# A change to a kernel

A Trainium2 kernel in raw Bass. Each change is traced through the code before it is run; then its result is given, and at the end why.

## The inputs

From the reference program:

~~~python
kernel_name = 'mk_seq_postln_d4_jaxref_r8_19e0b3'
~~~

The reference program's inputs, by name, type and shape:

~~~text
L0_attn_x: float32 [16, 256, 128]
L0_attn_Wq: float32 [6, 128, 128]
L0_attn_bq: float32 [6, 128]
L0_attn_Wk: float32 [6, 128, 128]
L0_attn_bk: float32 [6, 128]
L0_attn_Wv: float32 [6, 128, 128]
L0_attn_bv: float32 [6, 128]
L0_attn_Wo: float32 [6, 128, 128]
L0_attn_bo: float32 [6, 128]
L0_attn_W1: float32 [6, 128, 512]
L0_attn_b1: float32 [6, 512]
L0_attn_W2: float32 [6, 512, 128]
L0_attn_b2: float32 [6, 128]
L0_attn_ln1_g: float32 [6, 128]
L0_attn_ln1_b: float32 [6, 128]
L0_attn_ln2_g: float32 [6, 128]
L0_attn_ln2_b: float32 [6, 128]
L0_attn_lnf_g: float32 [128]
L0_attn_lnf_b: float32 [128]
L0_ffn_shared_w1: float32 [512, 128]
L0_ffn_shared_w2: float32 [128, 512]
L0_ffn_experts_w1: float32 [8, 512, 128]
L0_ffn_experts_w2: float32 [8, 128, 512]
L0_ffn_gate_w: float32 [8, 128]
L1_attn_p20_decay_log: float32 [64]
L1_attn_p20_theta: float32 [64]
L1_attn_ctrl_W: float32 [128, 544]
L1_attn_ctrl_b: float32 [544]
L1_attn_p20c_W: float32 [128, 384]
L1_attn_qconv_w: float32 [128, 4]
L1_attn_kconv_w: float32 [128, 4]
L1_attn_vconv_w: float32 [128, 4]
L1_attn_mnorm_scale: float32 [8]
L1_attn_vnorm_scale: float32 [128]
L1_attn_ramp_logit: float32 [128]
L1_attn_out_W: float32 [256, 128]
L1_attn_out_b: float32 [128]
L1_ffn_w_gate: float32 [352, 128]
L1_ffn_w_up: float32 [352, 128]
L1_ffn_w_down: float32 [128, 352]
L2_attn_Wq: float32 [128, 128]
L2_attn_bq: float32 [128]
L2_attn_Wk: float32 [128, 32]
L2_attn_bk: float32 [32]
L2_attn_Wv: float32 [128, 32]
L2_attn_bv: float32 [32]
L2_attn_Wc: float32 [32, 64]
L2_attn_We: float32 [64, 32]
L2_attn_Wo: float32 [128, 128]
L2_attn_bo: float32 [128]
L2_attn_gamma: float32 [128]
L2_attn_beta: float32 [128]
L2_ffn_w1_w: float32 [512, 128]
L2_ffn_w1_s: float32 [512]
L2_ffn_w2_w: float32 [512, 128]
L2_ffn_w2_s: float32 [512]
L2_ffn_h1_w: float32 [512, 512]
L2_ffn_h1_s: float32 [512]
L2_ffn_h2_w: float32 [512, 512]
L2_ffn_h2_s: float32 [512]
L2_ffn_w3_w: float32 [128, 512]
L2_ffn_w3_s: float32 [128]
L3_attn_Wq: float32 [128, 128]
L3_attn_Wk: float32 [128, 128]
L3_attn_Wv: float32 [128, 128]
L3_attn_Wo: float32 [128, 128]
L3_ffn_w_freq_real: float32 [128, 128]
L3_ffn_w_freq_imag: float32 [128, 128]
L3_ffn_bias: float32 [128]
~~~

## The kernel

This version passes the check below. Parts that the changes do not touch are left out, as marked.

~~~python
from contextlib import ExitStack
import numpy as np
import concourse.bass as bass
from concourse import mybir
ALU = mybir.AluOpType
ACT = mybir.ActivationFunctionType
AX_X = mybir.AxisListType.X
F32 = mybir.dt.float32
BF16 = mybir.dt.bfloat16
U32 = mybir.dt.uint32
P = 128
SEQS, S, D = 16, 256, 128
TOKENS = SEQS * S
GROUP = 512
GROUPS = TOKENS // GROUP
TILES = GROUP // P
ds = bass.ds
# ... lines 18 to 20 left out
def norm_vector(c, dve, nth, rows, rows_ready):
    norm_statistics(c, dve, nth, rows, rows_ready)
    norm_apply(c, dve, nth, rows)
# ... lines 24 to 26 left out
        last = nc_v(c).bn_stats(c.stats[:, t, :], rows[:, t, :])
# ... lines 28 to 31 left out
        last = nc_v(c).bn_aggr(c.meanvar[:, t, :], c.stats[:, t, :])
# ... lines 33 to 38 left out
        last = nc_v(c).tensor_scalar(c.normed[:, t, :], rows[:, t, :], c.meanvar[:, t, 0:1], c.rstd[:, t:t + 1],
                                     ALU.subtract, ALU.mult)
# ... lines 41 to 43 left out
def norm_pool(c, pool, nth):
    pool.wait_ge(c.s_vareps, nth + 1)
    c.nc.gpsimd.tensor_tensor(c.rstd[:], c.vareps[:], c.minus_half[:], ALU.pow).then_inc(c.s_rstd, 1)
def norm_tensor(c, pe, nth):
    pe.wait_ge(c.s_done, nth + 1)
    pe.wait_ge(c.s_normed, nth + 1)
    for t in range(TILES):
        last = c.nc.tensor.transpose(c.turned[:, t * P:(t + 1) * P], c.normed[:, t, :], c.ident[:])
    last.then_inc(c.s_turned, 1)
def norm_scalar(c, act, nth, at, gain=None, bias=None):
    act.wait_ge(c.s_turned, nth + 1)
    if gain is None:
        c.nc.scalar.activation(c.H[:, at], c.turned[:], ACT.Copy).then_inc(c.s_done, 1)
    else:
        c.nc.scalar.activation(c.H[:, at], c.turned[:], ACT.Identity, bias=bias, scale=gain).then_inc(c.s_done, 1)
def fetch_group(c, pool, nth, i):
    pool.wait_ge(c.s_done, nth + 1)
    c.nc.gpsimd.tensor_copy(c.cur[:], c.H[:, ds(i * GROUP, GROUP)]).then_inc(c.s_cur, 1)
# ... lines 62 to 68 left out
def fft_mix(c, base):
    nc = c.nc
    with ExitStack() as ctx:
        def sem(n): return c.sem(n)
        W = load_stage(c, ctx, "s8")
        freq_t = ctx.enter_context(nc.sbuf_tensor("freq_t", [P, 2, P], F32))
        mix = ctx.enter_context(nc.sbuf_tensor("mix", [P, P], F32))
        s_a, s_at, s_m, s_mix, s_rows = sem("fft_a_ready"), sem("fft_at_ready"), sem("fft_m_ready"), sem("fft_mix_ready"), sem("fft_rows_ready")
        bank = c.bank
# ... lines 78 to 101 left out
                    last = nc.tensor.matmul(bank[4][:, t * P:(t + 1) * P], c.ones[0:1, 0:P], W["bias"][0:1], start=False, stop=True)
# ... lines 103 to 105 left out
        def _(dve):
# ... lines 107 to 111 left out
            rows = bank[4][:].rearrange("p (t d) -> p t d", t=TILES)
# ... lines 113 to 119 left out
HEADS, HD, HT = 16, 8, 4
VW = HD + 1
SEQ_G = GROUP // S
# ... lines 123 to 125 left out
class AttentionSems:
    def __init__(self, sem):
        self.s_proj, self.s_qev, self.s_kev = sem("proj_ready"), sem("q_moved"), sem("k_moved")
        self.s_vp, self.s_v = sem("vproj_ready"), sem("v_moved")
        self.s_p1, self.s_mx = sem("scores_ready"), sem("max_taken")
        self.s_negmax, self.s_negpad, self.s_expneg = sem("negmax_ready"), sem("negpad_ready"), sem("expneg_ready")
        self.s_nm, self.s_qaug = sem("negmax_turned"), sem("q_augmented")
        self.s_p2, self.s_e = sem("scores_t_ready"), sem("exp_ready")
        self.s_ot, self.s_o = sem("sums_moved"), sem("sums_turned")
        self.s_pv, self.s_u = sem("pv_ready"), sem("masked_sum_ready")
        self.s_num0, self.s_num, self.s_rec, self.s_att = sem("masked_scaled"), sem("num_ready"), sem("rec_ready"), sem("att_ready")
        self.s_att_t, self.s_att_tm = sem("att_turned"), sem("att_t_moved")
        self.s_rows = sem("rows_ready")
class Attention:
    def __init__(self, c, ctx, tag, causal):
        nc = c.nc
        def sb(n, shape, dt=F32): return ctx.enter_context(nc.sbuf_tensor(tag + n, shape, dt))
        self.c, self.causal = c, causal
        self.q = sb("q", [P, HT, GROUP])
        self.k = sb("k", [P, HT, 4, GROUP])
        self.v = sb("v", [P, TILES, HEADS, 32])
        self.o_t = sb("o_t", [P, HT, S])
        self.mx = sb("mx", [P, JT, HEADS])
        self.negmax = sb("negmax", [P, JT, HEADS])
        self.negpad = sb("negpad", [P, JT, HEADS, 32])
        self.expneg = sb("expneg", [P, JT, HEADS])
        self.e = sb("e", [P, 2, JT, 4, S])
        self.num = sb("num", [P, JT * HEADS, VW])
        self.rec = sb("rec", [P, JT * HEADS])
        self.att = sb("att", [P, TILES, D])
        self.att_t = sb("att_t", [P, GROUP])
        self.sems = c.attention_sems
        b = c.bank
        self.p1 = [b[0], b[1]]
        self.p2 = [c.psum[:, 1024:2048].rearrange("p (t q) -> p t q", t=HT), b[4].rearrange("p (t q) -> p t q", t=HT)]
        self.misc, self.o = b[5], b[6]
        self.both = c.psum[:, 3072:4096]
# ... lines 163 to 169 left out
        c, nc, W = self.c, self.c.nc, self.masks
# ... lines 171 to 196 left out
        c, nc, W = self.c, self.c.nc, self.masks
# ... lines 198 to 318 left out
    def core_scalar(self, act, n):
        nc = self.c.nc
        for s in range(SEQ_G):
# ... lines 322 to 333 left out
            nc.scalar.activation(self.o_t[:].rearrange("p t q -> p (t q)"), self.both, ACT.Copy).then_inc(self.sems.s_ot, 1)
    def rows_tensor(self, pe, n, wo, bias=None):
# ... lines 336 to 343 left out
        last.then_inc(self.sems.s_rows, 1)
    def rows_scalar(self, act, n):
        act.wait_ge(self.sems.s_att_t, n + 1)
        self.c.nc.scalar.activation(self.att_t[:], self.misc, ACT.Copy).then_inc(self.sems.s_att_tm, 1)
def init_attention(c, A, pool, s_init, s_zero):
    c.nc.gpsimd.memset(A.v[:], 0.0).then_inc(s_zero, 1)
    pool.wait_ge(s_zero, 1)
    c.nc.gpsimd.memset(A.v[:].rearrange("p t h v -> p (t h) v")[:, :, 0:1], 1.0)
    c.nc.gpsimd.memset(A.negpad[:], 0.0).then_inc(s_init, 1)
def rope_attention(c, base):
    nc = c.nc
    with ExitStack() as ctx:
        def sem(n): return c.sem("rope_" + n)
        W = load_stage(c, ctx, "s7")
        A = Attention(c, ctx, "rope_", causal=True)
        neg = ctx.enter_context(nc.sbuf_tensor("rope_neg", [P, 2, JT, 2, S], BF16))
        A.masks = {"negq": neg[:, 0], "negk": neg[:, 1], "floor": W["floor"]}
# ... lines 361 to 372 left out
        def _(pool):
            init_attention(c, A, pool, s_init, sem("values_zeroed"))
# ... lines 375 to 378 left out
        def _(pe):
            W.wait(pe)
            pe.wait_ge(s_init, 2)
            with pe.Fori(0, GROUPS) as i:
                pe.wait_ge(c.s_cur, i + (base + 1))
                for w in range(2):
                    for T in range(HT):
                        m = w * HT + T
                        if m >= 1:
                            pe.wait_ge((A.sems.s_qev, A.sems.s_kev)[(m - 1) // HT], (i + n0) * HT + ((m - 1) % HT + 1))
                        wt = W["wqk"].rearrange("p (w x t n) -> p w x t n", w=2, x=2, t=HT)
                        nc.tensor.matmul(A.o, wt[:, w, 0, T], c.cur[:], start=True, stop=True)
                        nc.tensor.matmul(A.misc, wt[:, w, 1, T], c.cur[:], start=True, stop=True).then_inc(A.sems.s_proj, 1)
                pe.wait_ge(A.sems.s_kev, (i + n0) * HT + HT)
                for t in range(TILES):
                    last = nc.tensor.matmul(A.o[:, t * P:(t + 1) * P], c.cur[:, t * P:(t + 1) * P], W["wv"], start=True, stop=True)
                last.then_inc(A.sems.s_vp, 1)
# ... lines 396 to 399 left out
        def _(dve):
# ... lines 401 to 403 left out
            rows = A.o.rearrange("p (t d) -> p t d", t=TILES)
            with dve.Fori(0, GROUPS) as i:
                for w in range(2):
                    for T in range(HT):
                        m = w * HT + T
                        dve.wait_ge(A.sems.s_proj, (i + n0) * (2 * HT) + (m + 1))
                        rot = W["rot"].rearrange("p (w x n) -> p w x n", w=2, x=2)
                        nc.vector.tensor_tensor(t1[:], A.o, rot[:, w, 0], ALU.mult).then_inc(s_straight, 1)
                        nc.vector.tensor_tensor(t2[:], A.misc, rot[:, w, 1], ALU.mult).then_inc(s_swapped, 1)
                        dve.wait_ge(s_straight, i * (2 * HT) + (m + 1))
                        dve.wait_ge(s_swapped, i * (2 * HT) + (m + 1))
                        if w == 0:
                            nc.vector.tensor_tensor(A.q[:, T], t1[:], t2[:], ALU.add).then_inc(A.sems.s_qev, 1)
                        else:
# ... lines 418 to 420 left out
                            for g in range(4):
                                last = nc.vector.tensor_scalar(A.k[:, T, g], t3[:], W["heads"][:, g:g + 1], None, ALU.mult)
                            last.then_inc(A.sems.s_kev, 1)
                        dve.wait_ge((A.sems.s_qev, A.sems.s_kev)[w], (i + n0) * HT + (T + 1))
                dve.wait_ge(A.sems.s_vp, i + (n0 + 1))
                nc.vector.tensor_copy(A.v[:].rearrange("p t h v -> p (t h) v")[:, :, 1:VW],
                                      A.o.rearrange("p (h d) -> p h d", d=HD)).then_inc(A.sems.s_v, 1)
                A.core_vector(dve, i + n0)
                norm_vector(c, dve, i + base, rows, (A.sems.s_rows, i + (n0 + 1)))
        @block.scalar
        def _(act):
            with act.Fori(0, GROUPS) as i:
                A.core_scalar(act, i + n0)
                A.rows_scalar(act, i + n0)
                norm_scalar(c, act, i + base, ds(i * GROUP, GROUP))
    return base + GROUPS
LAYERS = 6
# ... lines 438 to 443 left out
SLOTS = 4
def _bit_rows():
    bits = ((np.arange(S)[None, :] >> np.arange(BITS)[:, None]) & 1).astype(np.float32)
    q = np.tile(bits * -FAR, (1, HEADS))
    k = np.concatenate([np.tile(bits, (1, HEADS)), -np.ones((3, HEADS * S), np.float32)])
# ... lines 449 to 460 stand in the diff
        self.s_turned, self.s_done = sem(tag + "turned_ready"), sem(tag + "group_done")
    def move(self, act, n, bank):
        act.wait_ge(self.s_rows, n + 1)
        self.c.nc.scalar.activation(self.rows[:].rearrange("p t d -> p (t d)"), bank, ACT.Copy).then_inc(self.s_moved, 1)
    def statistics(self, dve, n):
        V = self.c.nc.vector
        dve.wait_ge(self.s_moved, n + 1)
        for t in range(TILES):
            last = V.bn_stats(self.stats[:, t, :], self.rows[:, t, :])
        last.then_inc(self.s_stats, 1)
        dve.wait_ge(self.s_stats, n + 1)
        V.memset(self.c.scratch[:], 0.0)
        for t in range(TILES):
            last = V.bn_aggr(self.meanvar[:, t, :], self.stats[:, t, :])
        last.then_inc(self.s_meanvar, 1)
        dve.wait_ge(self.s_meanvar, n + 1)
        V.tensor_scalar(self.vareps[:], self.meanvar[:, :, 1], 1e-5, None, ALU.add).then_inc(self.s_vareps, 1)
    def root(self, pool, n):
        pool.wait_ge(self.s_vareps, n + 1)
        self.c.nc.gpsimd.tensor_tensor(self.rstd[:], self.vareps[:], self.c.minus_half[:], ALU.pow).then_inc(self.s_rstd, 1)
    def apply(self, dve, n):
        dve.wait_ge(self.s_rstd, n + 1)
        for t in range(TILES):
            last = self.c.nc.vector.tensor_scalar(self.normed[:, t, :], self.rows[:, t, :], self.meanvar[:, t, 0:1],
                                                  self.rstd[:, t:t + 1], ALU.subtract, ALU.mult)
        last.then_inc(self.s_normed, 1)
    def turn(self, pe, n, bank):
        pe.wait_ge(self.s_normed, n + 1)
        for t in range(TILES):
            last = self.c.nc.tensor.transpose(bank[:, t * P:(t + 1) * P], self.normed[:, t, :], self.c.ident)
        last.then_inc(self.s_turned, 1)
    def back(self, act, n, bank, at, gain, bias):
        act.wait_ge(self.s_turned, n + 1)
        self.c.nc.scalar.activation(self.c.H[:, at], bank, ACT.Identity, bias=bias, scale=gain).then_inc(self.s_done, 1)
def encoder(c, base):
    nc = c.nc
    with ExitStack() as ctx:
        own = []
        def sem(n):
            own.append(nc.alloc_semaphore(name="enc_" + n))
            return own[-1]
        def sb(n, shape, dt=F32): return ctx.enter_context(nc.sbuf_tensor("enc_" + n, shape, dt))
        W = load_stage(c, ctx, "s1")
        LQ, LR = load_stage(c, ctx, "layerq0"), load_stage(c, ctx, "layerr0")
        qs, ks = sb("qs", [P, SLOTS, HEADS, S], BF16), sb("ks", [P, SLOTS, HEADS, S], BF16)
# ... lines 506 to 518 left out
        att, att_t = sb("att", [P, TILES, D]), sb("att_t", [P, GROUP])
        held = sb("held", [P, 2, 2, GROUP])
        hidden = sb("hidden", [P, 2, 4, GROUP])
        N1, N2 = Chain(c, sb, sem, "n1_"), Chain(c, sb, sem, "n2_")
# ... lines 523 to 529 left out
        s_fallen, s_u, s_masked = sem("fallen_ready"), sem("masked_sum_ready"), sem("masked_scaled")
        s_p2, s_e, s_pv = sem("scores_t_ready"), sem("exp_ready"), sem("pv_ready")
        s_ot, s_o, s_num, s_rec, s_att = sem("sums_moved"), sem("sums_turned"), sem("num_ready"), sem("rec_ready"), sem("att_ready")
# ... lines 533 to 539 stand in the diff
        p2 = [c.psum[:, 1024:2048].rearrange("p (g q) -> p g q", g=4), bank[4].rearrange("p (g q) -> p g q", g=4)]
# ... lines 541 to 546 stand in the diff
        def at(layer, per, k, nxt=0):
            return layer * per + (nxt * per + k)
        ctx.callback(nc.all_engine_barrier)
        ctx.callback(nc.clear_and_free_semaphores, own)
        def load(eng, layer, nxt, u):
            g, slot = u // SEQ_G, u % SLOTS
            eng.wait_ge(s_stored[g % 2], at(layer, 512, 128 * (g // 2 + 1), nxt))
            for b in range(3):
                rows = slice(3 * HD * b, 3 * HD * (b + 1))
                eng.dma_start(qs[rows, slot].rearrange("p h q -> p (h q)"),
                             c.params["q_pieces"][g, u % 2].rearrange("a (d h) c -> (a d) (h c)", h=HEADS)).then_inc(s_loaded[slot], 16)
                eng.dma_start(ks[rows, slot].rearrange("p h q -> p (h q)"),
# ... lines 559 to 561 left out
        def _(sp):
# ... lines 563 to 565 left out
            for slot in range(SLOTS):
                rows = lambda a: a[:].bitcast(mybir.dt.uint16)[:, slot].rearrange("p h q -> p (h q)")
                sp.dma_start(rows(qs)[PIECES:KEYED], c.params["q_bits"]).then_inc(s_rows_in, 16)
                sp.dma_start(rows(ks)[PIECES:SCORED], c.params["k_bits"]).then_inc(s_rows_in, 16)
# ... lines 570 to 592 left out
            def attend(layer, last):
# ... lines 594 to 598 left out
                if not last:
                    sp.dma_start(LQ.sb[:], c.params["layerq"][1:][ds(layer, 1)].rearrange("l p w -> p (l w)")).then_inc(LQ.sem, 16)
                    first(layer, 1)
                    sp.wait_ge(N2.s_done, at(layer, GROUPS, 2 * GROUPS))
                    sp.dma_start(LR.sb[:], c.params["layerr"][1:][ds(layer, 1)].rearrange("l p w -> p (l w)")).then_inc(LR.sem, 16)
# ... lines 604 to 607 left out
            sp.wait_ge(s_pv, LAYERS * SEQS * HT)
            sp.dma_start(x0, c.x_t).then_inc(s_x0, 16)
        @block.gpsimd
        def _(pool):
            G = nc.gpsimd
            none = no[:].broadcast_to([P, GROUP])
            nought = no[:].unsqueeze(2).broadcast_to([P, JT, HEADS])
            def cut_pieces(layer, nxt, g, w):
# ... lines 616 to 618 left out
                G.tensor_tensor(mid, rest[:, w], none, ALU.add).then_inc(s_mid, 1)
                pool.wait_ge(s_mid, n + 1)
                G.tensor_tensor(low, rest[:, w], mid, ALU.subtract).then_inc(s_low, 1)
            def cut_maxima(layer, nxt, u):
# ... lines 623 to 628 left out
                G.tensor_tensor(piece(0), full(top[:, u % 2]), nought, ALU.add).then_inc(s_cut0, 1)
                pool.wait_ge(s_cut0, n + 1)
                G.tensor_tensor(full(left[:]), full(top[:, u % 2]), piece(0), ALU.subtract).then_inc(s_left0, 1)
                pool.wait_ge(s_left0, n + 1)
                G.tensor_tensor(piece(1), full(left[:]), nought, ALU.add).then_inc(s_cut1, 1)
                pool.wait_ge(s_cut1, n + 1)
                G.tensor_tensor(piece(2), full(left[:]), piece(1), ALU.subtract).then_inc(s_cut2, 1)
            def hold(layer, half, g):
                if half == 0:
                    pool.wait_ge(LR.sem, at(layer, 16, 16))
                    pool.wait_ge(N2.s_done, at(layer, GROUPS, g + 1))
                else:
                    pool.wait_ge(N1.s_done, at(layer, GROUPS, g + 1))
                if g >= 2:
                    pool.wait_ge((N1, N2)[half].s_rows, at(layer, GROUPS, g - 1))
                bias = (LR["bo"], LR["b2"])[half]
                G.tensor_tensor(held[:, half, g % 2], c.H[:, grp(g)], bias.broadcast_to([P, GROUP]), ALU.add).then_inc(s_held[half], 1)
# ... lines 646 to 649 left out
            G.memset(no[:], 0.0)
            G.memset(cut[:], 0.0)
            G.memset(v[:], 0.0).then_inc(s_zero, 1)
            pool.wait_ge(s_zero, 1)
# ... lines 654 to 659 stand in the diff
                    if u + 1 < SEQS:
                        cut_maxima(layer, 0, u + 1)
# ... lines 662 to 667 left out
                    elif m:
                        N1.root(pool, at(layer, GROUPS, m - 1))
                hold(layer, 0, GROUPS - 1)
                hold(layer, 1, 0)
                for g in range(GROUPS):
                    if g:
                        N2.root(pool, at(layer, GROUPS, g - 1))
                    if g == 1:
                        N1.root(pool, at(layer, GROUPS, GROUPS - 1))
                    if g == 3 and not last:
                        first(layer, 1)
                    if g + 1 < GROUPS:
# ... lines 680 to 699 stand in the diff
            def project(layer, nxt, g, w, b):
                pe.wait_ge(LQ.sem, at(layer, 16, 16, nxt))
                pe.wait_ge(N2.s_done, at(layer, GROUPS, g + 1, nxt))
                T_.matmul(b, LQ[("wq", "wk")[w]], c.H[:, grp(g)], start=True, stop=True).then_inc(s_proj, 1)
            def project_v(layer, nxt, g, b):
                for t in range(TILES):
                    a = g * GROUP + t * P
                    last = T_.matmul(b[:, t * P:(t + 1) * P], c.H[:, a:a + P], LQ["wv"], start=True, stop=True)
                last.then_inc(s_vp, 1)
            def fill(layer, nxt, u, f):
# ... lines 710 to 719 left out
                for i in range(2 + 2 * j):
                    h = (2 * f, 4 * (f - 8))[j] + i
                    kw = (S, P)[j]
                    last = T_.matmul(p1[f % 2][:, i * kw:(i + 1) * kw], qs[0:KEYED, slot, h, j * P:(j + 1) * P], ks[0:KEYED, slot, h, 0:kw],
# ... lines 724 to 770 left out
            def att_rows(layer, g, b):
                pe.wait_ge(s_att_tm, at(layer, GROUPS, g + 1))
                pe.wait_ge(s_held[0], at(layer, GROUPS, g + 1))
                for t in range(TILES):
                    sl = slice(t * P, (t + 1) * P)
                    T_.matmul(b[:, sl], att_t[:, sl], LR["wo"], start=True, stop=False)
                    last = T_.matmul(b[:, sl], held[:, 0, g % 2, sl], c.ident, start=False, stop=True)
                last.then_inc(N1.s_rows, 1)
            def up(layer, g):
                pe.wait_ge(N1.s_done, at(layer, GROUPS, g + 1))
                for f in range(4):
# ... lines 782 to 787 left out
                    T_.matmul(up_bank[f], LR["w1"][:, f * P:(f + 1) * P], c.H[:, grp(g)], start=True, stop=True).then_inc(s_h, 1)
            def down(layer, g):
                pe.wait_ge(s_held[1], at(layer, GROUPS, g + 1))
                if g:
                    pe.wait_ge(N2.s_moved, at(layer, GROUPS, g))
                else:
                    pe.wait_ge(s_num, at(layer, 32, 32))
                for t in range(TILES):
                    sl = slice(t * P, (t + 1) * P)
                    T_.matmul(down_bank[:, sl], held[:, 1, g % 2, sl], c.ident, start=True, stop=False)
                    for f in range(4):
                        if t == 0:
# ... lines 800 to 805 stand in the diff
                    m, odd = u // 2, u % 2
                    for T in range(HT):
                        fills = (lambda k: fill(layer, 0, u + 2, 3 * T + k)) if u + 2 < SEQS else (lambda k: None)
# ... lines 809 to 812 left out
                        if T == 0 and not odd and m + 2 < GROUPS:
                            if m >= 2:
                                pe.wait_ge(N1.s_done, at(layer, GROUPS, m - 1))
# ... lines 816 to 821 left out
                        if T == 1 and odd:
                            if m + 1 < GROUPS:
                                pe.wait_ge(s_v, at(layer, GROUPS, m + 2))
                            else:
                                pe.wait_ge(N1.s_moved, at(layer, GROUPS, m))
# ... lines 827 to 841 left out
                        if T == 0 and not odd:
                            if m + 2 < GROUPS:
                                pe.wait_ge(s_rest, at(layer, 2 * GROUPS, 2 * (m + 2) + 1))
                            else:
                                pe.wait_ge(N1.s_done, at(layer, GROUPS, m - 1))
                            masked_sum(layer, u)
                        if T == 0 and odd and m + 1 < GROUPS:
                            if m:
                                pe.wait_ge(N1.s_moved, at(layer, GROUPS, m))
# ... lines 851 to 866 left out
                for g in range(GROUPS):
# ... lines 868 to 873 left out
                    if g == 3 and not last_layer:
                        pe.wait_ge(N1.s_done, at(layer, GROUPS, GROUPS))
                        for w in range(2):
                            project(layer, 1, 0, w, bank[w])
                    if g == 4 and not last_layer:
                        pe.wait_ge(s_rest, at(layer, 2 * GROUPS, 3, 1))
                        project_v(layer, 1, 0, bank[0])
                    if g == 5 and not last_layer:
                        for f in range(3, 6):
                            fill(layer, 1, 0, f)
                    if g == 6 and not last_layer:
                        for f in range(9, 12):
                            fill(layer, 1, 0, f)
                    if g == 7 and not last_layer:
                        for f in range(3, 6):
                            fill(layer, 1, 1, f)
                        pe.wait_ge(N2.s_done, at(layer, GROUPS, GROUPS + 6))
                        turn_max(layer, 1, 0)
                    down(layer, g)
                    if g:
                        if g == 1:
                            pe.wait_ge(N1.s_done, at(layer, GROUPS, GROUPS - 1))
                        elif g == 7 and not last_layer:
                            pe.wait_ge(s_nmm, at(layer, SEQS, 1, 1))
                        else:
                            pe.wait_ge(N2.s_done, at(layer, GROUPS, GROUPS + g - 1))
                        N2.turn(pe, at(layer, GROUPS, g - 1), misc)
                    if g == 2:
                        pe.wait_ge(s_att_tm, at(layer, GROUPS, GROUPS))
                        N1.turn(pe, at(layer, GROUPS, GROUPS - 1), bank[0])
                    if g == 3 and not last_layer:
# ... lines 905 to 910 stand in the diff
                            fill(layer, 1, u, f)
                if not last_layer:
                    for f in range(9, 12):
# ... lines 914 to 919 stand in the diff
            for g in range(2):
                for w in range(2):
# ... lines 922 to 928 left out
                    fill(0, 0, u, f)
            turn_max(0, 0, 0)
# ... lines 931 to 943 stand in the diff
            def rest_of(layer, nxt, g, w, b):
                n = at(layer, 2 * GROUPS, 2 * g + w, nxt)
# ... lines 946 to 950 left out
            def move_v(layer, nxt, g, b):
                dve.wait_ge(s_vp, at(layer, GROUPS, g + 1, nxt))
                s = SEQ_G * g % SLOTS
                for i in range(SEQ_G):
                    bias = LQ["bv"].rearrange("p (h d) -> p h d", d=HD).unsqueeze(1).broadcast_to([P, JT, HEADS, HD])
                    last = V.tensor_tensor(v[:, s + i, :, :, 1:VW], b[:, i * S:(i + 1) * S].rearrange("p (c h d) -> p c h d", c=JT, d=HD), bias, ALU.add)
# ... lines 957 to 972 left out
            def normalise(layer, u, half):
# ... lines 974 to 983 left out
                if u % 2 == 0 and u and half == 0:
                    dve.wait_ge(s_att_t, at(layer, GROUPS, u // 2))
# ... lines 986 to 991 stand in the diff
                    for T in range(HT):
                        red = (lambda k: reduce(layer, 0, u + 2, 3 * T + k)) if u + 2 < SEQS else (lambda k: None)
# ... lines 994 to 1004 left out
                        if T == 1 and odd and m:
                            N1.statistics(dve, at(layer, GROUPS, m - 1))
                        if T == 1 and u:
                            normalise(layer, u - 1, 1)
                        if T == 2 and odd and m:
                            N1.apply(dve, at(layer, GROUPS, m - 1))
# ... lines 1011 to 1013 left out
                for g in range(1, GROUPS + 1):
                    n = at(layer, GROUPS, g - 1)
                    go_on = not last
                    if g > 1:
                        dve.wait_ge(N2.s_turned, n)
                    N2.statistics(dve, n)
                    if g == 1:
                        N1.statistics(dve, at(layer, GROUPS, GROUPS - 1))
# ... lines 1022 to 1030 left out
                    N2.apply(dve, n)
                    if g == 1:
                        N1.apply(dve, at(layer, GROUPS, GROUPS - 1))
                    if g == 3 and go_on:
                        for w in range(2):
                            rest_of(layer, 1, 1, w, bank[w])
                    if 4 <= g < GROUPS and go_on:
# ... lines 1038 to 1043 stand in the diff
            dve.wait_ge(s_init, 1)
            for g in range(2):
                for w in range(2):
                    rest_of(0, 0, g, w, bank[w])
            move_v(0, 0, 0, bank[0])
            for u in range(2):
                for f in range(FILLS):
                    reduce(0, 0, u, f)
# ... lines 1052 to 1060 stand in the diff
            def high(layer, nxt, g, w, b):
                act.wait_ge(s_proj, at(layer, 2 * GROUPS, 2 * g + w + 1, nxt))
                if g >= 2:
                    act.wait_ge(s_stored[g % 2], at(layer, 512, 128 * (g // 2), nxt))
                A.activation(pieces[:, g % 2, w, 0], b, ACT.Identity, bias=LQ[("bq", "bk")[w]]).then_inc(s_high, 1)
            def move_max(layer, nxt, u):
                act.wait_ge(s_nm, at(layer, SEQS, u + 1, nxt))
                A.activation(turned_max[:], misc[0:3 * HEADS, 0:S], ACT.Copy).then_inc(s_nmm, 1)
            def fall(layer, nxt, u):
                act.wait_ge(s_top, at(layer, SEQS, u + 1, nxt))
                A.activation(fallen[:, u % 2], top[:, u % 2], ACT.Exp, scale=-HD ** -0.5).then_inc(s_fallen, 1)
            def expo(layer, u, T):
                if 4 * u + T >= 2:
                    act.wait_ge(s_pv, at(layer, SEQS * HT, 4 * u + T - 1))
                for ch in range(JT):
                    act.wait_ge(s_p2, at(layer, 128, 8 * u + 2 * T + ch + 1))
                    A.activation(e_of(T, ch), p2[ch], ACT.Exp, scale=HD ** -0.5).then_inc(s_e, 1)
            def move_sums(layer, u, half):
                act.wait_ge(s_pv, at(layer, SEQS * HT, 4 * u + 2 * half + 2))
                A.activation(o_t[:, 2 * half:2 * half + 2].rearrange("p t q -> p (t q)"), bank[6 + half], ACT.Copy).then_inc(s_ot, 1)
            def move_att(layer, g, b):
                act.wait_ge(s_att_t, at(layer, GROUPS, g + 1))
                A.activation(att_t[:], b, ACT.Copy).then_inc(s_att_tm, 1)
            def gelu(layer, g):
                if g >= 2:
                    act.wait_ge(N2.s_rows, at(layer, GROUPS, g - 1))
                for f in range(4):
                    act.wait_ge(s_h, at(layer, 4 * GROUPS, 4 * g + f + 1))
                    A.activation(hidden[:, g % 2, f], up_bank[f], ACT.Gelu, bias=LR["b1"][:, f:f + 1]).then_inc(s_g, 1)
            def back1(layer, g, b):
# ... lines 1091 to 1096 stand in the diff
                    m, odd = u // 2, u % 2
                    for T in range(HT):
# ... lines 1099 to 1103 left out
                        if T == 0 and odd and m:
                            N1.move(act, at(layer, GROUPS, m - 1), misc)
# ... lines 1106 to 1120 left out
                for g in range(GROUPS):
# ... lines 1122 to 1125 left out
                    if g == 1:
                        N1.move(act, at(layer, GROUPS, GROUPS - 1), bank[1])
# ... lines 1128 to 1133 left out
                    if g:
                        act.wait_ge(N2.s_normed, at(layer, GROUPS, g))
# ... lines 1136 to 1147 stand in the diff
                for w in range(2):
                    high(0, 0, g, w, bank[w])
            fall(0, 0, 0)
            move_max(0, 0, 0)
# ... lines 1152 to 1162 stand in the diff
def experts(c, base):
    nc = c.nc
    with ExitStack() as ctx:
        def sem(n): return c.sem("moe_" + n)
        def sb(n, shape, dt=F32): return ctx.enter_context(nc.sbuf_tensor("moe_" + n, shape, dt))
        W = load_stage(c, ctx, "s2")
# ... lines 1169 to 1178 left out
        acc = sb("acc", [P, TILES, D])
# ... lines 1180 to 1194 left out
        def _(pe):
            W.wait(pe)
            with pe.Fori(0, GROUPS) as i:
                pe.wait_ge(c.s_cur, i + (base + 1))
# ... lines 1199 to 1201 left out
                def up(e):
                    for f in range(FC):
# ... lines 1204 to 1207 left out
                        nc.tensor.matmul(c.bank[1 + f], W["w1"][:, at:at + P], c.cur[:], start=True, stop=True).then_inc(s_h, 1)
# ... lines 1209 to 1286 left out
class Quantiser:
    def __init__(self, c, ctx, tag, blocks):
        nc = c.nc
        def sb(n, shape, dt=F32): return ctx.enter_context(nc.sbuf_tensor(tag + n, shape, dt))
        self.nc, self.blocks = nc, blocks
        self.xn, self.low, self.high = sb("xn", [P, blocks, BLK]), sb("low", [P, blocks, BLK]), sb("high", [P, blocks, BLK])
        self.scale, self.inv, self.half = sb("scale", [P, blocks]), sb("inv", [P, blocks]), sb("half", [P, blocks])
        self.sem = c.sem(tag + "step")
    def run(self, dve, n, x, out, done):
        nc = self.nc
        B = x.shape[1]
        xn, low, high = self.xn[:, 0:B], self.low[:, 0:B], self.high[:, 0:B]
        scale, inv, half = self.scale[:, 0:B], self.inv[:, 0:B], self.half[:, 0:B]
# ... lines 1300 to 1303 left out
        step(1, nc.vector.tensor_reduce(scale, x, AX_X, ALU.max, apply_absolute_value=True))
# ... lines 1305 to 1319 left out
def fp4_network(c, base):
    nc = c.nc
    with ExitStack() as ctx:
        def sem(n): return c.sem("fp4_" + n)
        def sb(n, shape, dt=F32): return ctx.enter_context(nc.sbuf_tensor("fp4_" + n, shape, dt))
        W = load_stage(c, ctx, "s4")
# ... lines 1326 to 1337 left out
        s_hq, s_ht, s_htm, s_rows = sem("h_rounded"), sem("h_turned"), sem("h_moved"), sem("rows_ready")
        bank = c.bank
# ... lines 1340 to 1349 left out
        def _(pe):
# ... lines 1351 to 1359 left out
            with pe.Fori(0, GROUPS) as i:
                pe.wait_ge(c.s_cur, i + (base + 1))
# ... lines 1362 to 1388 left out
                last.then_inc(s_rows, 1)
                norm_tensor(c, pe, i + base)
        @block.vector
        def _(dve):
# ... lines 1393 to 1395 left out
            rows = bank[6].rearrange("p (t d) -> p t d", t=TILES)
# ... lines 1397 to 1408 left out
        def _(act):
            for m in range(3):
                act.wait_ge(s_wtp, m + 1)
                nc.scalar.activation(wt[:, m * FF4P:(m + 1) * FF4P], bank[1][:, 0:FF4P], ACT.Copy).then_inc(s_wt, 1)
            with act.Fori(0, GROUPS) as i:
                act.wait_ge(s_xt, i + 1)
                nc.scalar.activation(xq[:], bank[1], ACT.Copy).then_inc(s_xtm, 1)
# ... lines 1416 to 1427 left out
def linear_attention(c, base):
    nc = c.nc
    with ExitStack() as ctx:
        def sem(n): return c.sem("lin_" + n)
        def sb(n, shape, dt=F32): return ctx.enter_context(nc.sbuf_tensor("lin_" + n, shape, dt))
        W = load_stage(c, ctx, "s5")
# ... lines 1434 to 1442 left out
        inner = sb("inner", [P, GROUP])
        both = sb("both", [P, GROUP])
# ... lines 1445 to 1450 left out
        s_rows, s_rows2 = sem("rows_ready"), sem("sum_rows_ready")
        bank = c.bank
# ... lines 1453 to 1548 left out
        def _(dve):
            W.wait(dve)
            rows = bank[6].rearrange("p (t d) -> p t d", t=TILES)
            with dve.Fori(0, GROUPS) as i:
# ... lines 1553 to 1573 left out
                for m in range(U):
# ... lines 1575 to 1579 left out
                    bias = W["bq"][:, m % HT:m % HT + 1] if m >= HT else 0.0
# ... lines 1581 to 1626 left out
def ternary_network(c, base):
    nc = c.nc
    with ExitStack() as ctx:
        def sem(n): return c.sem("ter_" + n)
        def sb(n, shape, dt=F32): return ctx.enter_context(nc.sbuf_tensor("ter_" + n, shape, dt))
        W = load_stage(c, ctx, "s6")
# ... lines 1633 to 1636 left out
        s_p, s_g, s_y, s_sum, s_rows = sem("product_ready"), sem("gelu_ready"), sem("y_ready"), sem("sum_ready"), sem("rows_ready")
        bank = c.bank
# ... lines 1639 to 1680 left out
        def _(dve):
            W.wait(dve)
            rows = bank[1].rearrange("p (t d) -> p t d", t=TILES)
# ... lines 1684 to 1711 left out
        def sem(n): return c.sem("del_" + n)
        def sb(n, shape, dt=F32, ctx=ctx): return ctx.enter_context(nc.sbuf_tensor("del_" + n, shape, dt))
        W = load_stage(c, ctx, "s3")
# ... lines 1715 to 1717 left out
        bank = c.bank
# ... lines 1719 to 1724 left out
def delta_inputs(c, base, W, q_all, k_all, ka_all, dec_all, bv_all, pn_all):
    nc = c.nc
    with ExitStack() as ctx:
        def sem(n): return c.sem("din_" + n)
        def sb(n, shape, dt=F32): return ctx.enter_context(nc.sbuf_tensor("din_" + n, shape, dt))
# ... lines 1730 to 1735 left out
        root, pn = sb("root", [P, GROUP]), sb("pn", [P, GROUP])
# ... lines 1737 to 1743 left out
        s_cur = sem("group_fetched")
        s_moved = sem("normed_kept")
        s_out = sem("group_through")
        s_fill = sem("filled")
        bank = c.bank
# ... lines 1749 to 1751 left out
        both = lambda a: a[:].unsqueeze(1).broadcast_to([P, SEQ_G, S])
# ... lines 1753 to 1919 left out
        def sem(n): return c.sem("rule_" + n)
        def sb(n, shape, dt=F32): return ctx.enter_context(nc.sbuf_tensor("rule_" + n, shape, dt))
# ... lines 1922 to 1929 left out
        bank = c.bank
# ... lines 1931 to 1990 left out
def delta_output(c, base, W, pn_all, o_all):
    nc = c.nc
    with ExitStack() as ctx:
        def sem(n): return c.sem("dout_" + n)
        def sb(n, shape, dt=F32): return ctx.enter_context(nc.sbuf_tensor("dout_" + n, shape, dt))
        o, pn, sq, root, inv, nr = (sb(n, [P, GROUP]) for n in ("o", "pn", "sq", "root", "inv", "nr"))
        gate, y = sb("gate", [P, TILES, D]), sb("y", [P, TILES, D])
        s_o, s_sq, s_sum, s_root, s_inv, s_nr = sem("o_fetched"), sem("squared"), sem("summed"), sem("root_ready"), sem("inv_ready"), sem("normed")
        s_gp, s_gate, s_out, s_y0, s_y = sem("gate_product"), sem("gate_ready"), sem("projected"), sem("gated"), sem("y_ready")
        bank = c.bank
# ... lines 2001 to 2040 left out
        def _(dve):
            rows = lambda b: bank[b].rearrange("p (t d) -> p t d", t=TILES)
# ... lines 2043 to 2053 left out
class load_stage:
    def __init__(self, c, ctx, name):
        self.layout, width = c.layouts[name]
        self.sb = ctx.enter_context(c.nc.sbuf_tensor(f"par_{name}", [P, width], F32))
        self.sem = c.sem(f"par_{name}_loaded")
        self.src = c.params[name]
# ... lines 2060 to 2070 left out
        def sb(n, shape, dt=F32): return ctx.enter_context(nc.sbuf_tensor(n, shape, dt))
        def sem(n): return ctx.enter_context(nc.semaphore(n))
        c.sem, c.attended = sem, 0
        c.attention_sems = AttentionSems(lambda n: sem("att_" + n))
        c.H = sb("H", [P, TOKENS])
        c.cur = sb("cur", [P, GROUP])
# ... lines 2077 to 2081 left out
        c.normed = sb("normed", [P, TILES, P])
# ... lines 2083 to 2085 left out
        c.psum = ctx.enter_context(nc.psum_tensor("psum", [P, 8 * 512], F32))
        c.bank = [c.psum[:, b * 512:(b + 1) * 512] for b in range(8)]
        c.turned = c.bank[0]
        c.s_cur, c.s_stats, c.s_meanvar, c.s_vareps = sem("group_ready"), sem("stats_ready"), sem("meanvar_ready"), sem("vareps_ready")
        c.s_rstd, c.s_normed, c.s_turned, c.s_done = sem("rstd_ready"), sem("normed_ready"), sem("turned_ready"), sem("group_done")
        C = load_stage(c, ctx, "const")
        c.C = C
        c.ident = C["ident"]
# ... lines 2094 to 2110 left out
        base = 0
# ... lines 2112 to 2145 left out
        add = np.where(seen, 0.0, neg)
# ... lines 2147 to 2266 left out
~~~

## The check

Each version is built for the chip and then run in the instruction-level simulator with its race detector on. The run must end, and the outputs must be finite and agree with the reference within bounds. A version can fail by a data race, a semaphore race, a deadlock, NaN or inf, wrong values, a read of memory that it has not written, or a refusal by the build. The simulator fills memory that was never written with NaN and refuses most reads of bytes that still belong to an earlier tile.

## Change 1, to the kernel above

~~~diff
--- before.py
+++ after.py
@@ -449,12 +449,12 @@
     short = lambda a: (np.ascontiguousarray(a, np.float32).view(np.uint32) >> 16).astype(np.uint16)
     return {"q_bits": short(q), "k_bits": short(k)}
 class Chain:
-    def __init__(self, c, sb, sem, tag):
+    def __init__(self, c, sb, sem, tag, rows=None, normed=None):
         self.c = c
-        self.rows = sb(tag + "rows", [P, TILES, D])
+        self.rows = sb(tag + "rows", [P, TILES, D]) if rows is None else rows
         self.stats, self.meanvar = sb(tag + "stats", [P, TILES, 6]), sb(tag + "meanvar", [P, TILES, 2])
         self.vareps, self.rstd = sb(tag + "vareps", [P, TILES]), sb(tag + "rstd", [P, TILES])
-        self.normed = sb(tag + "normed", [P, TILES, D])
+        self.normed = sb(tag + "normed", [P, TILES, D]) if normed is None else normed
         self.s_rows, self.s_moved = sem(tag + "rows_ready"), sem(tag + "rows_moved")
         self.s_stats, self.s_meanvar, self.s_vareps = sem(tag + "stats_ready"), sem(tag + "meanvar_ready"), sem(tag + "vareps_ready")
         self.s_rstd, self.s_normed = sem(tag + "rstd_ready"), sem(tag + "normed_ready")
@@ -533,7 +533,7 @@
         s_att_t, s_att_tm = sem("att_turned"), sem("att_t_moved")
         s_held = [sem("held1"), sem("held2")]
         s_h, s_g = sem("hidden_ready"), sem("gelu_ready")
-        s_x0, s_rows3 = sem("x0_loaded"), sem("last_rows_ready")
+        s_x0, s_inner, s_sum = sem("x0_loaded"), sem("inner_ready"), sem("sum_ready")
         bank = c.bank
         misc = bank[5]
         p1 = [bank[0], bank[1]]
@@ -541,6 +541,11 @@
         o = [bank[6].rearrange("p (t q) -> p t q", t=2), bank[7].rearrange("p (t q) -> p t q", t=2)]
         up_bank, down_bank = [bank[2], bank[3], bank[4], bank[6]], bank[7]
         x0 = ks[:].rearrange("p a h q -> p (a h q)")[:, 0:2 * TOKENS].bitcast(F32)
+        spare = lambda i: qs[:].rearrange("p a h q -> p (a h q)")[:, 2 * i * GROUP:2 * (i + 1) * GROUP].bitcast(F32)
+        tiled = lambda a: a.rearrange("p (t d) -> p t d", t=TILES)
+        N3 = Chain(c, sb, sem, "n3_", tiled(spare(0)), tiled(spare(1)))
+        N4 = Chain(c, sb, sem, "n4_", tiled(spare(2)), tiled(spare(3)))
+        inner, both = spare(4), spare(5)
         grp = lambda g: slice(g * GROUP, (g + 1) * GROUP)
         zero = W["zero"].rearrange("p (c q) -> p c q", c=JT)
         e_of = lambda T, ch: (e[:, T % 2, 0:HT * S].rearrange("p (g q) -> p g q", g=4), e[:, T % 2, HT * S:].rearrange("p (g q) -> p g q", g=4))[ch]
@@ -654,6 +659,19 @@
             G.memset(v[:].rearrange("p s c h v -> p (s c h) v")[:, :, 0:1], 1.0).then_inc(s_init, 1)
             first(0, 0)
             cut_maxima(0, 0, 0)
+            def close(k):
+                if 0 <= k - 2 < GROUPS:
+                    N3.root(pool, k - 2)
+                if 0 <= k - 4 < GROUPS:
+                    N4.root(pool, k - 4)
+                if 0 <= k - 3 < GROUPS:
+                    g = k - 3
+                    if g == 0:
+                        pool.wait_ge(s_x0, 16)
+                    else:
+                        pool.wait_ge(N4.s_rows, g)
+                    pool.wait_ge(s_inner, g + 1)
+                    G.tensor_tensor(both, inner, x0[:, grp(g)], ALU.add).then_inc(s_sum, 1)
             def attend(layer, last):
                 for u in range(SEQS):
                     m = u // 2
@@ -680,20 +698,15 @@
                         hold(layer, 1, g + 1)
                     if g == 6 and not last:
                         cut_maxima(layer, 1, 0)
+                    if last:
+                        close(g)
                 N2.root(pool, at(layer, GROUPS, GROUPS - 1))
+                if last:
+                    for k in range(GROUPS, GROUPS + 4):
+                        close(k)
             for layer in range(LAYERS - 1):
                 attend(layer, False)
             attend(LAYERS - 1, True)
-            pool.wait_ge(N2.s_done, GROUPS * (LAYERS + 1))
-            with pool.Fori(0, GROUPS) as i:
-                fetch_group(c, pool, i + base, i)
-                norm_pool(c, pool, i + base)
-            pool.wait_ge(s_x0, 16)
-            with pool.Fori(0, GROUPS) as i:
-                n = i + (base + GROUPS)
-                pool.wait_ge(c.s_done, n + 1)
-                G.tensor_tensor(c.cur[:], c.H[:, ds(i * GROUP, GROUP)], x0[:, ds(i * GROUP, GROUP)], ALU.add).then_inc(c.s_cur, 1)
-                norm_pool(c, pool, n)
         @block.tensor
         def _(pe):
             T_ = nc.tensor
@@ -800,6 +813,31 @@
                             pe.wait_ge(s_g, at(layer, 4 * GROUPS, 4 * g + f + 1))
                         last = T_.matmul(down_bank[:, sl], hidden[:, g % 2, f, sl], LR["w2"][:, f * P:(f + 1) * P], start=False, stop=(f == 3))
                 last.then_inc(N2.s_rows, 1)
+            def rows_of(chain, src, b):
+                for t in range(TILES):
+                    last = T_.transpose(b[:, t * P:(t + 1) * P], src[:, t * P:(t + 1) * P], c.ident)
+                last.then_inc(chain.s_rows, 1)
+            def close(k):
+                if 0 <= k - 2 < GROUPS:
+                    g = k - 2
+                    pe.wait_ge(N2.s_done, GROUPS * LAYERS + g + 1)
+                    if g >= 3:
+                        pe.wait_ge(N4.s_moved, g - 2)
+                    rows_of(N3, c.H[:, grp(g)], bank[0])
+                if 0 <= k - 3 < GROUPS:
+                    g = k - 3
+                    if g >= 3:
+                        pe.wait_ge(N4.s_done, g - 2)
+                    N3.turn(pe, g, bank[1])
+                if 0 <= k - 4 < GROUPS:
+                    g = k - 4
+                    pe.wait_ge(s_sum, g + 1)
+                    pe.wait_ge(N3.s_moved, min(g + 3, GROUPS))
+                    rows_of(N4, both, bank[0])
+                if 0 <= k - 5 < GROUPS:
+                    g = k - 5
+                    pe.wait_ge(s_inner, min(g + 3, GROUPS))
+                    N4.turn(pe, g, bank[1])
             def attend(layer, last_layer):
                 pe.wait_ge(LR.sem, at(layer, 16, 16))
                 for u in range(SEQS):
@@ -905,6 +943,8 @@
                         for w in range(2):
                             pe.wait_ge(s_rest, at(layer, 2 * GROUPS, 1 + w, 1))
                             project(layer, 1, 1, w, bank[w])
+                    if last_layer:
+                        close(g)
                     if 4 <= g and not last_layer:
                         u, f0 = ((0, 0), (0, 6), (1, 0), (1, 6))[g - 4]
                         for f in range(f0, f0 + 3):
@@ -914,6 +954,9 @@
                         fill(layer, 1, 1, f)
                 pe.wait_ge(N2.s_done, at(layer, GROUPS, 2 * GROUPS - 1))
                 N2.turn(pe, at(layer, GROUPS, GROUPS - 1), misc)
+                if last_layer:
+                    for k in range(GROUPS, GROUPS + 5):
+                        close(k)
             W.wait(pe)
             pe.wait_ge(s_init, 1)
             pe.wait_ge(s_rows_in, 32 * SLOTS)
@@ -931,13 +974,6 @@
             for layer in range(LAYERS - 1):
                 attend(layer, False)
             attend(LAYERS - 1, True)
-            with pe.Fori(0, 2 * GROUPS) as i:
-                n = i + base
-                pe.wait_ge(c.s_cur, n + 1)
-                for t in range(TILES):
-                    last = T_.transpose(bank[6][:, t * P:(t + 1) * P], c.cur[:, t * P:(t + 1) * P], c.ident)
-                last.then_inc(s_rows3, 1)
-                norm_tensor(c, pe, n)
         @block.vector
         def _(dve):
             V = nc.vector
@@ -986,6 +1022,19 @@
                 t0 = JT * (u % 2)
                 out = att[:, t0:t0 + JT, half * (D // 2):(half + 1) * (D // 2)].rearrange("p j (h d) -> p j h d", d=HD)
                 V.tensor_tensor(out, num[:, half, :, :, 1:VW], rec[:, half].unsqueeze(3).broadcast_to([P, JT, hh, HD]), ALU.mult).then_inc(s_att, 1)
+            def close(k):
+                if 0 <= k - 2 < GROUPS:
+                    N3.statistics(dve, k - 2)
+                if 0 <= k - 4 < GROUPS:
+                    N4.statistics(dve, k - 4)
+                if 0 <= k - 2 < GROUPS:
+                    if k - 2:
+                        dve.wait_ge(N3.s_turned, k - 2)
+                    N3.apply(dve, k - 2)
+                if 0 <= k - 4 < GROUPS:
+                    if k - 4:
+                        dve.wait_ge(N4.s_turned, k - 4)
+                    N4.apply(dve, k - 4)
             def attend(layer, last):
                 for u in range(SEQS):
                     m, odd = u // 2, u % 2
@@ -1038,6 +1087,11 @@
                         u, f0 = ((0, 0), (0, 6), (1, 0), (1, 6))[g - 4]
                         for f in range(f0, f0 + 3):
                             reduce(layer, 1, u, f)
+                    if last:
+                        close(g)
+                if last:
+                    for k in range(GROUPS + 1, GROUPS + 4):
+                        close(k)
             W.wait(dve)
             h = c.H[:].rearrange("p (g s) -> p g s", s=S)
             V.tensor_tensor(h, h, W["pos"].unsqueeze(1).broadcast_to([P, SEQS, S]), ALU.add).then_inc(N2.s_done, GROUPS)
@@ -1052,9 +1106,6 @@
             for layer in range(LAYERS - 1):
                 attend(layer, False)
             attend(LAYERS - 1, True)
-            rows = bank[6].rearrange("p (t d) -> p t d", t=TILES)
-            with dve.Fori(0, 2 * GROUPS) as i:
-                norm_vector(c, dve, i + base, rows, (s_rows3, i + 1))
         @block.scalar
         def _(act):
             A = nc.scalar
@@ -1091,6 +1142,25 @@
                 N1.back(act, at(layer, GROUPS, g), b, grp(g), LR["g1"], LR["be1"])
             def back2(layer, g):
                 N2.back(act, at(layer, GROUPS, g), misc, grp(g), LR["g2"], LR["be2"])
+            def close(k):
+                if 0 <= k - 2 < GROUPS:
+                    if k - 2:
+                        act.wait_ge(N3.s_normed, k - 2)
+                    N3.move(act, k - 2, bank[0])
+                if 0 <= k - 3 < GROUPS:
+                    g = k - 3
+                    act.wait_ge(N3.s_turned, g + 1)
+                    if g:
+                        act.wait_ge(s_sum, g)
+                    A.activation(inner, bank[1], ACT.Identity, bias=W["bf"], scale=W["gf"]).then_inc(s_inner, 1)
+                if 0 <= k - 4 < GROUPS:
+                    if k - 4:
+                        act.wait_ge(N4.s_normed, k - 4)
+                    N4.move(act, k - 4, bank[0])
+                if 0 <= k - 5 < GROUPS:
+                    g = k - 5
+                    act.wait_ge(N4.s_turned, g + 1)
+                    A.activation(c.H[:, grp(g)], bank[1], ACT.Copy).then_inc(N4.s_done, 1)
             def attend(layer, last):
                 act.wait_ge(LR.sem, at(layer, 16, 16))
                 for u in range(SEQS):
@@ -1136,12 +1206,17 @@
                     N2.move(act, at(layer, GROUPS, g), down_bank)
                     if g:
                         back2(layer, g - 1)
+                    if last:
+                        close(g)
                     if g == 2:
                         back1(layer, GROUPS - 1, bank[0])
                     if g == 3 and not last:
                         for w in range(2):
                             high(layer, 1, 1, w, bank[w])
                 back2(layer, GROUPS - 1)
+                if last:
+                    for k in range(GROUPS, GROUPS + 5):
+                        close(k)
             W.wait(act)
             act.wait_ge(LQ.sem, 16)
             for g in range(2):
@@ -1152,11 +1227,7 @@
             for layer in range(LAYERS - 1):
                 attend(layer, False)
             attend(LAYERS - 1, True)
-            with act.Fori(0, GROUPS) as i:
-                norm_scalar(c, act, i + base, ds(i * GROUP, GROUP), W["gf"], W["bf"])
-            with act.Fori(0, GROUPS) as i:
-                norm_scalar(c, act, i + (base + GROUPS), ds(i * GROUP, GROUP))
-    return base + 2 * GROUPS
+    return base
 EXPERTS = 8
 FF = 4 * D
 FC = FF // P
~~~

### Trace

1. The diff in order.
- `Chain.__init__`: optional `rows` and `normed` views.
- Semaphores: `s_rows3` goes, `s_inner` and `s_sum` come.
- `spare(i)`: fp32 views over `qs`; N3 and N4 are Chains on spare 0-3; `inner, both` are spare 4 and 5.
- Pool: `close(k)`, called at the end of trip g when `last`, then k = 8..11; the old tail goes.
- PE: `rows_of`, `close(k)`, k = 0..7 in the loop, then 8..12; banks 0 and 1.
- DVE: `close(g)` for g = 1..8, then k = 9..11.
- ACT: `close(g)` after `back2(layer, g-1)`, before `back1(layer, GROUPS - 1, bank[0])` at g == 2; then k = 8..12.
- Return becomes `base`.

2. Shapes. `qs` holds 4*16*256 = 16384 bf16 per partition. `spare(i)` takes 1024 bf16, 512 fp32; six use 6144 elements, 12288 bytes. Slot 0 is 4096 bf16 and slot 1 the next 4096, so the spares lie in slots 0 and 1. `tiled` gives [P,4,128]. In `move`, `self.rows[:].rearrange("p t d -> p (t d)")` works on a view; `bn_stats` indexes it likewise. Four new small tiles per chain are added: 24+8+4+4 fp32, 160 bytes, twice. Growth is small.

3. Is `qs` still read when N3.rows is first written? The first write is ACT `N3.move(act, 0, bank[0])` at k=2, which waits `N3.s_rows` >= 1. PE raises that after `rows_of` at k=2, behind all of the last layer's fills in PE order. PE's earlier matmuls complete in order by the skill's statement that matmuls start and complete in program order, so PE's reads of `qs` are finished. Writes: the loads into `qs` by `load` are only for units that fills waited upon. In the last layer no next-layer load occurs (`if not last`). `x0` in `ks` was already gated by `s_pv`.

4. Does the DMA write of `s_rows_in` bits matter? Those rows were written once and awaited by PE at the start. The chain reaches ACT through PE. Closed.

5. Semaphore values. N2.s_done is seeded with GROUPS by the `pos` add. Layer L group g finishes at `8 + 8L + g + 1`; for layer 5, 48 + g + 1, and `GROUPS * LAYERS + g + 1` is 48 + g + 1. Correct. N3 and N4 semaphores begin at 0; `root(pool, k-2)` waits vareps >= k-1. Correct.

6. PE trip k=2, g=0: wait N2.s_done >= 49. ACT's `back2(layer, 0)` runs at its g=1, after N2.turn(0), which PE issues at g=1. Reached. Then transposes into bank[0]. At g == 2, before, PE issues `N1.turn(..., bank[0])` for group 7 of layer 5, then `close(2)` rewrites bank[0] with rows of H group 0. ACT reads the N1 turn out of bank[0] in `back1(layer, GROUPS - 1, bank[0])`, which stands after `close(g)` on ACT. Which is first on PE? The N1.turn hunk `if g == 2:` precedes the `if g == 3` block and `if last_layer: close(g)`, so PE writes N1.turn first, then rows_of at once.

7. Question: does any wait in PE `close(2)` cover ACT's `back1` read of bank[0]? The lines are `pe.wait_ge(N2.s_done, GROUPS * LAYERS + g + 1)` with value 49, and `if g >= 3: pe.wait_ge(N4.s_moved, g - 2)`, not taken. N2.s_done 49 comes from ACT `back2(layer, 0)`, executed in ACT's trip g=1. That needs trip 1's N2.turn(0).

8. Checking the trip number. PE trip g=1: `if g:` N2.turn(0). ACT trip g=1: N2.move(1), then back2(0). ACT trip g=2: N2.move(2), `back2(1)`, `close(2)`, `back1(7, bank[0])`. So back1 follows `N3.move(act, 0, bank[0])` on ACT. N3.move(0) waits N3.s_rows >= 1, raised by PE after it has overwritten bank[0]. Hence the back1 read, issued afterwards, certainly finds bank[0] holding the transposed rows of H group 0 in place of the turned N1 result, unless ACT's order differs.

9. Reading that order again in the diff: the context is `N2.move(act, ..., down_bank)`, `if g: back2(layer, g - 1)`, `+ if last: close(g)`, `if g == 2: back1(layer, GROUPS - 1, bank[0])`. Confirmed. `Chain.back` reads `bank` after `act.wait_ge(self.s_turned, n + 1)`, which is met already. So H group 7 becomes gain * (H group 0) + bias in place of the normalised rows.

10. Could PE block instead? PE's `rows_of(N3)` at k=2 has only N2.s_done >= 49, met in ACT's trip 1. Nothing between N1.turn and rows_of on PE waits for N1.s_done 48 of the last layer: the printed `if g == 3 and not last_layer: pe.wait_ge(N1.s_done, at(layer, GROUPS, GROUPS))` is skipped in the last layer. The overwrite is certain, and there is no hang.

11. How does the detector see it? N1.turn's write and rows_of's write are both PE, in order. ACT's back1 read against PE's rows_of write: the read comes after N3.move's wait on N3.s_rows, so that write is ordered before it. The next PE write of bank[0] is `rows_of(N3)` for k=3, g=1: wait N2.s_done >= 50, raised by `back2(1)` in ACT trip 2, before `close(2)` and back1. No N4.s_moved wait (g >= 3 only). So k=3's write of bank[0] is not ordered after N3.move(0), nor after back1.

12. Does something in PE trip 3 order it otherwise? Trip 3 has `down(layer, 3)`, which waits `s_held[1]`, `N2.s_moved` at 3 (ACT trip 2's move, before close(2)) and s_g for g=3. ACT's gelu(3) is in left-out lines of ACT's trip, probably a trip ahead. PE also waits N2.s_done 48+3-1 = 50 before N2.turn(2), and N2.turn waits `N2.s_normed` for n=2. DVE N2.apply(2) is in DVE's g=3 trip, after DVE `close(2)`, which does `N3.statistics(dve, 0)`, waiting N3.s_moved >= 1. N2.statistics for that trip and N2.apply follow in DVE order, so N2.s_normed orders N3.move(0) before PE's turn in trip 3. Thus N3.move(0) is covered. back1, next on ACT after N3.move, signals N1.s_done 48; `hold(layer, 1, 7)` in Pool's trip 6 and `up(layer, 7)` are the printed waiters, and neither is in PE's trip 3 before `close(3)`. If gelu(3) sits in ACT's trip 3, s_g is a cover.

13. That gelu place lies in left-out lines 1122-1133, so the race on back1 against k=3 is unsettled. The s_g wait for `down(3)` follows gelu(3); were it in trip 2 before N2.move, it would precede back1. The wrong read of step 8 stands on every schedule.

14. Remaining places briefly. Bank[1], k=3: `N3.turn` follows `N1.move(act, ..., bank[1])` at ACT trip 1, done before. `N4.s_rows` wait in Pool for `both`, `s_sum` for `inner`: matched. DVE k=11 runs N4 7; PE k=12 turns it; ACT k=12 writes H. Counts meet.

15. Forecast: bank[0] is overwritten by rows of group 0 before back1 reads it, so H group 7 of the last layer is finite but wrong, and it then feeds the FFN. That fault is certain; the race of step 11 is only possible. Wrong values are the likeliest first failure.

Verdict before the run: it gives wrong values (chance of passing: 5 in 100).

### Result

The version failed with a data race.

~~~text
PsumBankConflict: PSUM bank conflict (core 0): PE WRITE(psum) and the earlier Activation READ(psum) both use PSUM bank 0, partitions 0-31, and nothing orders them: the earlier instruction is Activation instruction #2122 and engine PE is only synchronized with Activation instructions through #2121.
Prior Instruction I-31569 : ACT Activation wait:S[enc_n1_turned_ready]>=48 out=[dt.float32@H_set+3584:[[4096, 128], [1, 512]]] in=[dt.float32@psum_set:[[4096, 128], [1, 512]], dt.float32@par_layerr0_set+1159:[[1162, 128], [1, 1]], dt.float32@par_layerr0_set+1158:[[1162, 128], [1, 1]], 0] func=ActivationFunctionType.Identity  update:S[enc_n1_group_done]++1
Current Instruction I-20185 :  PE Matmult wait:S[enc_n2_group_done]>=50 out=[dt.float32@psum_set:[[4096, 128], [1, 128]]] in=[dt.float32@par_const_set:[[128, 128], [1, 128]], dt.float32@H_set+512:[[4096, 128], [1, 128]]] start_tensor_calc=True stop_tensor_calc=True is_transpose=True tile_size=(128, 128) tile_position=(0, 0) 
~~~

## Trying a fix

Step 11 found it: ACT #2122 is `back1`, `enc_n1_turned_ready` 48; PE's transpose after `enc_n2_group_done` 50 knows only #2121, `back2(1)`. Repair: `back1` first, PE waiting `N1.s_done` 48, which also cures step 8. Same slip: `N4.turn` 6 and 7 overwrite bank 1 without waiting for `N4.s_done`.

~~~diff
--- before.py
+++ after.py
@@ -822,4 +822,6 @@
                     g = k - 2
                     pe.wait_ge(N2.s_done, GROUPS * LAYERS + g + 1)
+                    if g == 0:
+                        pe.wait_ge(N1.s_done, GROUPS * LAYERS)
                     if g >= 3:
                         pe.wait_ge(N4.s_moved, g - 2)
@@ -838,4 +840,6 @@
                     g = k - 5
                     pe.wait_ge(s_inner, min(g + 3, GROUPS))
+                    if g >= 6:
+                        pe.wait_ge(N4.s_done, g)
                     N4.turn(pe, g, bank[1])
             def attend(layer, last_layer):
@@ -1207,8 +1211,8 @@
                     if g:
                         back2(layer, g - 1)
+                    if g == 2:
+                        back1(layer, GROUPS - 1, bank[0])
                     if last:
                         close(g)
-                    if g == 2:
-                        back1(layer, GROUPS - 1, bank[0])
                     if g == 3 and not last:
                         for w in range(2):
~~~

PE now keeps bank 0 until `back1` has raised `N1.s_done` to 48, and ACT reaches `back1` without needing N3's rows, so no cycle forms. At k = 11 and 12 the waits for `N4.s_done` 6 and 7 refer to the previous ACT `close`, which is reachable. The other bank handovers recount well through the DVE and Pool waits. What remains is a fault behind left-out lines, or at the stage boundary now that `c.s_done` no longer covers the last writes of `H`. Chance of passing: 82 in 100.

The patched version passed the check.

The run confirms that the patched version passes; it was not run on a chip. Both bank 0 faults are cured by order that they need. PE gives up transposing group 0 before `back1`. The first try's "knows only #2121, `back2(1)`" is false: `close(2)` stood between, so `N3.move`, ordered through DVE, is the ACT instruction just before `back1`. No run tested the `N4.s_done` hunk alone, so its need rests on the printed waits, counted below.

## Why change 1 failed

The rule is the Trainium skill's on PSUM: a PE write meeting a ScalarE read in one bank and quadrant raises PSUM_COLLISION. Before the change `pool.wait_ge(N2.s_done, GROUPS * (LAYERS + 1))` held the tail, through `c.s_cur`, until after `back1` in ACT order.

A chip is harmed: even without a timing overlap, `back1` reads bank 0 after PE has already overwritten it at k = 2.

The trace in hindsight. Step 15 is wrong in ranking. Steps 11 and 12 had found the exact pair, but step 15 called the race "only possible", though the detector stops at an unordered access during the run, before any output is compared. The value fault of step 8 is real by the code and the patched version lacks it: PE now waits for `back1` before overwriting.

Step 11's claim that the k = 3 write is not ordered after `N3.move(0)` is false, as step 12 found; only `back1` is uncovered. Step 9's formula is loose: bank 0 then holds group 0 transposed, with tokens on the partitions. Step 13 rightly left the race on `back1` open, since the place of gelu is not printed; the message settles it. Step 8's "certainly" holds for the loss of the turned N1 result, but not for group 0: the unordered k = 3 write may already have put group 1 there.

Step 14's "Counts meet" missed a race that needs no unseen line. At k = 11 PE runs `N4.turn(pe, 6, bank[1])` behind s_sum 8, s_inner 8 and N4.s_normed 7. On ACT at k = 10 these reach at most `N4.move(6)`; the read of bank[1] into H for g = 5 follows it, uncovered. At k = 12 the read for g = 6 is uncovered in the same way. The patched version adds `pe.wait_ge(N4.s_done, g)` for both. No run showed this race.

Bank 0 needs no such wait at k = 11: s_sum 8 comes from Pool's `close(10)`, after `N4.root(pool, 6)`, which waits for DVE's statistics of g = 6 and so for `N4.move(6)`. Tracing the drain trips would have forecast a data race.

To carry over. When a tail is interleaved into a loop over shared PSUM banks, list for each PE rewrite the last access to that bank by each other engine and the wait that covers it, directly or through a further engine, including the drain trips where an alternating stage has dropped out. A proven unordered access ranks ahead of wrong values, since it stops the run before outputs are compared.
